# A change to a kernel

A Trainium2 kernel in raw Bass. Each change is traced through the code before it is run; then its result is given, and at the end why.

## The inputs

From the reference program:

~~~python
kernel_name = 'mk_seq_preln_d1_jaxref_r4_45ac32'
~~~

The reference program's inputs, by name, type and shape:

~~~text
L0_attn_x: float32 [2, 2048, 256]
L0_attn_W_B: float32 [16, 256]
L0_attn_W_C: float32 [16, 256]
L0_attn_W_dt1: float32 [64, 256]
L0_attn_W_dt2: float32 [256, 64]
L0_attn_b_dt2: float32 [256]
L0_attn_log_A: float32 [256, 16]
L0_attn_D_skip: float32 [256]
L0_ffn_Wr: float32 [256, 8]
L0_ffn_br: float32 [8]
L0_ffn_W1: float32 [8, 256, 1024]
L0_ffn_b1: float32 [8, 1024]
L0_ffn_W2: float32 [8, 1024, 256]
L0_ffn_b2: float32 [8, 256]
~~~

## The kernel

This version passes the check below. Parts that the changes do not touch are left out, as marked.

~~~python
from contextlib import ExitStack
from itertools import accumulate
import numpy as np
import concourse.bass as bass
from concourse import mybir
F32 = mybir.dt.float32
BF16 = mybir.dt.bfloat16
U32 = mybir.dt.uint32
ALU = mybir.AluOpType
ACT = mybir.ActivationFunctionType
AX = mybir.AxisListType
P = 128
B, T, D = 2, 2048, 256
N = 16
R = 64
E, H = 8, 1024
ROWS = B * T
TC = 512
NC = T // TC
NQ = B * NC
TI = TC // P
KD = D // P
KH = H // P
ITEMS = N * KD
# ... lines 25 to 27 left out
BATCHES = ((0, 4), (4, 7), (7, 8))
NT = NQ * TI
KEPT = [m // N % NC < NC - 1 for m in range(N * NQ)]
KEPT_POOL = [0, *accumulate(k and POOLED[KD * m] for m, k in enumerate(KEPT))]
KEPT_VECTOR = [0, *accumulate(k and not POOLED[KD * m] for m, k in enumerate(KEPT))]
POOL_PAIRS = [m for m in range(N * NQ) if POOLED[KD * m]]
HALF = P // 2
BAND = 2 * (HALF + 1)
NR, NA, NH, NHC, NCS, NW, NB = 3, 4, 8, 8, 3, 4, 6
CBD = 2 * N + R
CS = 32
FULL = ROWS // P
SPLIT = (27, 29, 31, 33)
MT = FULL + len(SPLIT)
ENTRIES = FULL + 2 * len(SPLIT)
ROUND = float(3 * 2 ** 22)
SURE = -(-(BATCHES[0][1] * TC - E * (P - 1)) // P)
HEAD = 12
LOOPED = 24
LEVELS = BATCHES[0][1] * TI
CAP = ROWS // P
FAR_A, FAR_B = E * CAP, 2 * E * CAP + 1
FAR = float(ROWS)
EPS = 1e-5
SMALL = dict(ident=P, logA=KD * N, wr=KD * CS, umask=1, wcd=KD * CBD, wdt2=D, skip=D, band=HALF + 1, last=1,
             b1=E * KH, tri=P, e_less8=E, e_base=E, tok0=NT, j128=32, tile_no=ENTRIES - SURE, turned=2 * len(SPLIT), br=E)
# ... lines 54 to 56 left out
    OFF[_name] = (_at, _at + _w)
    _at += _w
SW = _at
FIRST = ("xn0", "xn1", "bcd", "brow", "dt2_0", "dt2_1", "vlast")
FIRST_BANK = (1, 0, 1, 0, 1, 0, 1)
SOON = 4
# ... lines 63 to 69 stand in the diff
        at = {1: [("cbt", q)], 3: [("xn0", q + 1), ("xn1", q + 1)], 4: [("bcd_a", q + 1)], 5: [("bcd", q + 1)],
              6: [("brow", q + 1)], 7: [("dt2_0", q + 1)], 10: [("dt2_1", q + 1), ("vlast", q + 1)], 13: [("u_a", q)],
              14: [("u01", q), ("u23", q)]}
        if q:
            at |= {8: [("xnr0", q - 1)], 9: [("xnr1", q - 1)], 11: [("routeT", q - 1)], 12: [("route", q - 1)]}
        if q == BATCHES[0][1] + 1:
            at |= {0: [("rank", BATCHES[0][1] - 1)]}
    else:
        at = {1: [("cbt", q)], 3: [("u_a", q)], 4: [("u01", q), ("u23", q)], 6: [("lists", 0)],
# ... lines 79 to 85 stand in the diff
for _hop in ([(name, 0) for name in FIRST] + [x for q in range(NQ) for _, some in sorted(hops(q).items()) for x in some if x[0] not in PARTS]
             + list(TAIL)):
    _name, _q = _hop
    HOP[_hop] = len(HOP)
    BANK[_hop] = 2 if _hop in LATE else int(_name in ODD) if len(BANK) >= len(FIRST) else FIRST_BANK[len(BANK)]
    BEFORE[_hop], _on[BANK[_hop]] = _on[BANK[_hop]], _hop
    if _name in ("dt2_0", "dt2_1"):
        READ[_hop] = ("dt", KD * _q + int(_name[-1]) + 1)
    elif _name == "route":
        READ[_hop] = ("lg", _q + 1)
    elif _name == "lists":
        READ[_hop] = ("ids", _q + 1)
    elif _name in ("spread", "shift"):
        READ[_hop] = ("spread", _q if _name == "spread" else len(BATCHES))
    elif _name == "turn":
        READ[_hop] = ("xT", 2)
    elif _name == "rank":
        READ[_hop] = ("slot", [b for _, b in BATCHES].index(_q + 1) + 1)
    else:
        _by = "freev" if _name in ("u01", "u23") else "free"
        _read[_by] += 1
        READ[_hop] = (_by, _read[_by])
def wait(eng, sem, value):
    if not (isinstance(value, int) and value <= 0):
        eng.wait_ge(sem, value)
# ... lines 111 to 122 left out
def wait_alone(eng, sem, value, met):
    value = value if isinstance(value, int) else eng.to_reg(value)
    eng.wait_ge(met, 1)
    eng.wait_ge(sem, value)
def expert_tiles(eng, step):
# ... lines 128 to 132 left out
    for t in range(LOOPED, MT):
        step(t, t % 4, t // 4)
def split(t):
    return isinstance(t, int) and t in SPLIT
def entry(t, half=0):
    if not isinstance(t, int):
        return t
    past = sum(x < t for x in SPLIT)
    return FULL + 2 * past + half if split(t) else t - past
def fetched(t):
    return entry(t, int(split(t)))
def build(nc, x, small, w1, w2, b2, out):
    with ExitStack() as ctx:
# ... lines 146 to 160 left out
        ident = col("ident")
# ... lines 162 to 169 left out
        def x_ahead(q):
            half, at = divmod((q - 1) * TI * D, E * H)
# ... lines 172 to 177 left out
        HB, HC, AT, CT = 0, NH, NH + NHC, NH + NHC + NA
# ... lines 179 to 181 left out
        RINGS = (E * KH * D - ring_at) // TC
        CbX = sb("CbX", [P, (CT + NB - RINGS) * TC])
# ... lines 184 to 201 left out
        tail = sb("tail", [P, TI * D])
# ... lines 203 to 206 left out
        hlast = [sb(f"hlast{b}", [P, ITEMS]) for b in range(B)]
# ... lines 208 to 217 left out
        rs = [sb(f"rs{i}", [P, TI]) for i in range(2)]
# ... lines 219 to 231 left out
        runs = [stx[:, 0:E * (LEVELS + 1)]] + [sb(f"run{a}", [P, E * ((b - a) * TI + 1)])[:, :]
                                               for a, b in BATCHES[1:]]
# ... lines 234 to 238 left out
        yo = [CbX[:, i * D:(i + 1) * D] for i in range(4)]
        mrow = [bcds[:, :], mag[:, 0:2 * D], mag[:, 2 * D:4 * D], Csbs[:, H:H + 2 * D]]
        b1c = [sb(f"b1c{i}", [P, KH]) for i in range(4)]
# ... lines 242 to 248 left out
        zeros = tail[:, 0:BAND]
        big = tail[:, 0:TC]
        big2 = tail[:, TC:2 * TC]
# ... lines 252 to 254 left out
        tile_cu = sb("tile_cu", [P, ENTRIES], U32)
        b1d = [sb(f"b1d{i}", [P, KH]) for i in range(len(SPLIT))]
        gsp = [sb(f"gsp{i}", [P, 1], U32) for i in range(len(SPLIT))]
        hs = xnrTs[:, :]
        w2c = row[:, :, :].rearrange("p i d -> p (i d)")
        pairs = tail[:, 256:256 + E]
        ones = tail[:, 264:264 + E]
        odd_at = tail[:, 272:272 + E + 1]
        odd_step = tail[:, 288:288 + E + 1]
        lists_in = z[1][:, HALF:HALF + E * CAP]
        farf = z[1][:, E * CAP:2 * E * CAP]
        ids = sb("ids", [P, FAR_B + 1], U32)
        most = max(b - a for a, b in BATCHES[1:]) * TI
        listed = row[:, 0, 0:E * CAP]
        counts = dts[0][:, 0:E * CAP]
        counted = sb("counted", [P, E * CAP], BF16)
# ... lines 271 to 281 stand in the diff
        bank = [WW[:, i * 512:(i + 1) * 512] for i in range(NW)]
        misc = [ps(f"misc{i}", [P, 512]) for i in range(2)]
        YY = ps("YY", [P, 1024])
        def spot(name, q):
            return (misc[0][:, :], misc[1][:, :], YY[:, 512:1024])[BANK[name, q]]
        def unit(m):
# ... lines 288 to 290 left out
        scratch = misc[1][:, 288:512]
        hps = [WW[:, 0:1024], WW[:, 1024:2048]]
        xTps = YY[:, 0:D]
        yps = misc
# ... lines 295 to 298 left out
        s_b2 = sem("b2_loaded")
# ... lines 300 to 306 left out
        s_pconst = sem("gpsimd_constants_built")
# ... lines 308 to 341 left out
        s_rt = sem("routing_steps")
        s_oh = sem("onehot_ready")
        s_slot = sem("slots_ready")
# ... lines 345 to 351 left out
        s_ids = sem("lists_turned_kept")
# ... lines 353 to 361 left out
        s_gsp = sem("split_indices_ready")
# ... lines 363 to 367 left out
        s_yp = sem("output_product")
        s_yb = sem("residual_with_bias")
        s_yo = sem("output_ready")
# ... lines 371 to 374 left out
        def wait_read(eng, name, q):
            which, count = READ[name, q]
            eng.wait_ge(read_by[which], count)
        @block.sync
        def _(eng):
# ... lines 380 to 391 left out
            def spread_C(m):
# ... lines 393 to 395 left out
                if m >= NB:
                    wait(eng, s_hc, vector_before(last_use(m - NB) + 1))
                    wait(eng, s_Cs, pool_before(last_use(m - NB) + 1))
# ... lines 399 to 430 left out
            def load_lists():
                eng.wait_ge(s_scat, 16 * TI * BATCHES[0][1])
# ... lines 433 to 437 left out
            def refill_rings():
                end = ITEMS * NQ
                for g in range(end - 2 * NHC, end + 4):
                    if g == end - 2:
                        eng.wait_ge(s_wv, end)
                        eng.dma_start(b2_sb[:, 0:band_at], b2[:, 0:band_at]).then_inc(s_b2, 16)
# ... lines 444 to 446 left out
                    if g < end and place(g)[2]:
                        c = place(g)[0] * N + place(g)[1]
                        if c + NB >= N * NQ and CT + c % NB < RINGS:
                            wait(eng, s_hc, vector_before(g + 1))
                            wait(eng, s_Cs, pool_before(g + 1))
# ... lines 452 to 462 left out
            eng.dma_start(b2_sb[:, band_at:], b2[:, band_at:]).then_inc(s_b2, 16)
# ... lines 464 to 471 left out
        def _(eng):
            eng.memset(ones_bf[:, :], 1.0).then_inc(s_pconst, 1)
            eng.memset(zeros, 0.0).then_inc(s_pconst, 1)
            eng.memset(mhalf[:, :], -0.5).then_inc(s_pconst, 1)
            eng.memset(eps[:, :], EPS).then_inc(s_pconst, 1)
            eng.memset(zero[:, :], 0.0).then_inc(s_pconst, 1)
            eng.memset(row[:, 0, 0:KD * P], 0.0).then_inc(s_pconst, 1)
            eng.memset(cbrow[:, :, :], 0.0).then_inc(s_pconst, 1)
            eng.memset(z[1][:, :], FAR).then_inc(s_far, 1)
            eng.wait_ge(s_pconst, 7)
            eng.memset(cbrow[:, :, N:N + 1], 1.0).then_inc(s_pconst, 1)
            eng.wait_ge(s_pconst, 8)
            own = {"n": 0}
            def rstd(which, count):
                eng.wait_ge(s_var[which], count)
                wait(eng, (s_xn, s_xn2)[which], count - 1)
# ... lines 488 to 523 left out
            def make_band(pair):
                q, p = divmod(pair, N // 2)
                wait_read(eng, "brow", q)
                wait(eng, s_wv, 4 * (pair - NR + 1))
                eng.tensor_tensor(bands[pair % NR].rearrange("p i (t s) -> p i t s", s=2),
                                  col("band").unsqueeze(1).unsqueeze(3).to_broadcast([P, TI, HALF + 1, 2]),
                                  brow[q % B][:, :, N + 2 * p:N + 2 * p + 2].unsqueeze(2)
                                  .to_broadcast([P, TI, HALF + 1, 2]), ALU.mult).then_inc(s_R, 1)
            def keep_h(m):
# ... lines 533 to 535 left out
                eng.tensor_tensor(hlast[q % B][:, h * N + n:h * N + n + 2], last_of_pair(m),
                                  vlast[q % B][:, h * N + n:h * N + n + 2], ALU.subtract).then_inc(s_hl, 1)
            def make_hc(g):
# ... lines 539 to 541 left out
                wait(eng, s_y, g - NHC + 1)
                eng.tensor_tensor(hc[g % NHC], hb_of(g), Csb[i % NCS][:, :], ALU.mult).then_inc(s_hcp, 1)
            def enlist(tiles):
                wait_alone(eng, s_slot, 1, s_pconst)
                for k in tiles:
                    eng.indirect_dma_start(
                        out=lists, out_offset=bass.IndirectOffsetOnAxis(ap=slotu[:, k:k + 1], axis=0),
                        in_=col("tok0", k, k + 1), in_offset=None).then_inc(s_scat, 16)
            def emit(q):
                b, first, last = q % B, q == 0, q == NQ - 1
                for n in range(N):
# ... lines 553 to 577 left out
                    if last and n in (8, 10, 13):
                        t = (8, 10, 13).index(n)
                        gather(t, t, 0)
                        b1_copy(t, t)
            def gather(t, u, r):
                if isinstance(t, int) and t in (0, SURE):
                    eng.wait_ge(s_ids, 1 if t == 0 else 2)
                    eng.wait_ge(s_store, 16 * (BATCHES[0][1] if t == 0 else NQ))
# ... lines 586 to 596 stand in the diff
                    out=mrow[u], out_offset=None, in_=token_rows[0:listed, :],
                    in_offset=bass.IndirectOffsetOnAxis(ap=index[:, :], axis=0),
                    bounds_check=listed - 1, oob_is_err=False).then_inc(s_row[u], 16)
            def b1_copy(t, u):
                wait(eng, s_g, t - 3)
                if split(t):
                    e = eng.value_load(tile_eu[0:1, bass.ds(entry(t, 1), 1)], min_val=0, max_val=E - 1)
                    eng.tensor_copy(b1d[SPLIT.index(t)][:, :], sm[:, bass.ds(e * KH + OFF["b1"][0], KH)])
                e = eng.value_load(tile_eu[0:1, bass.ds(entry(t), 1)], min_val=0, max_val=E - 1)
                eng.tensor_copy(b1c[u][:, :], sm[:, bass.ds(e * KH + OFF["b1"][0], KH)]).then_inc(s_b1, 1)
            def put(t, u):
                wait_alone(eng, s_yo, t + 1, s_pconst)
                eng.indirect_dma_start(
                    out=outrows, out_offset=bass.IndirectOffsetOnAxis(ap=ocol[u][:, :], axis=0),
# ... lines 611 to 613 left out
            eng.tensor_tensor(sg0[:, :], ve[0][:, :], rs[0][:, :], ALU.mult).then_inc(s_sg, 1)
            for pair in range(2):
                make_band(pair)
            row_products(0, 0)
            start_ahead(1, 1, SOON + 1)
            for q in range(NQ):
                emit(q)
            if pooled(ITEMS * NQ - 1):
# ... lines 622 to 632 stand in the diff
                eng.wait_ge(s_out[u], 16 * ((MT - u + 3) // 4))
        @block.scalar
        def _(eng):
            eng.preload_act_table_set("natural_log_exp_and_others")
            eng.wait_ge(s_small, 16)
            eng.activation(negA[:, :], col("logA"), ACT.Exp).then_inc(s_Ae, 1)
            def evac(name, q):
# ... lines 640 to 643 left out
                elif name == "bcd":
                    wait(eng, s_crow, 16 * q)
                    eng.activation(bcd[0:CBD, :], source[0:CBD, :], ACT.Copy).then_inc(s_free, 1)
                elif name == "brow":
                    eng.activation(brow[b], source[:, 0:TI * 2 * N].rearrange("p (i n) -> p i n", n=2 * N),
                                   ACT.Copy).then_inc(s_free, 1)
                elif name in ("dt2_0", "dt2_1"):
                    h = int(name[-1])
                    eng.activation(mag[:, h * TC:(h + 1) * TC], source[:, :], ACT.Abs).then_inc(s_pab, 1)
                elif name == "vlast":
                    eng.activation(vlast[b][:, :], source[:, 0:KD * N], ACT.Copy).then_inc(s_free, 1)
                elif name == "cbt":
                    eng.activation(cbt, source[:, 0:P], ACT.Copy).then_inc(s_free, 1)
                elif name == "routeT":
                    eng.activation(routed, source[:, 0:P], ACT.Copy).then_inc(s_free, 1)
                elif name in ("xnr0", "xnr1"):
                    eng.activation(xnrT[int(name[-1])], source[:, :], ACT.Copy).then_inc(s_free, 1)
            def soft_exp(q, h):
                part = slice(h * TC, (h + 1) * TC)
                eng.wait_ge(s_pab, KD * q + h + 1)
                eng.activation(mag[:, part], mag[:, part], ACT.Exp, scale=-1.0).then_inc(s_pms, 1)
            def soft_log(q, h):
                part = slice(h * TC, (h + 1) * TC)
                eng.wait_ge(s_pms, KD * q + h + 1)
                eng.activation(mag[:, part], mag[:, part], ACT.Ln, bias=1.0).then_inc(s_pm, 1)
            def norm1(q, tiles, rs, nm):
                for i in tiles:
                    ins = eng.activation(xin[q % B][:, i, :], xin[q % B][:, i, :], ACT.Identity,
                                         scale=rs[:, i:i + 1], bias=nm[:, i:i + 1])
                if TI - 1 in tiles:
                    ins.then_inc(s_xn, 1)
            def norm2(q, tiles):
                if 0 in tiles:
                    eng.wait_ge(s_rs[1], q + 1)
                for i in tiles:
                    ins = eng.activation(row[:, i, 0:D], row[:, i, D:2 * D], ACT.Identity,
                                         scale=rs[1][:, i:i + 1], bias=nm[1][:, i:i + 1])
                if TI - 1 in tiles:
                    ins.then_inc(s_xn2, 1)
            def copy_C(g):
# ... lines 684 to 686 left out
                wait(eng, s_hcp, i - NCS + 1)
                eng.activation(Csb[i % NCS][:, :], Cb[m % NB], ACT.Copy, scale=invA[:, h * N + n:h * N + n + 1])\
                   .then_inc(s_Cs, 1)
            def exp_a(g):
# ... lines 691 to 695 left out
                wait(eng, s_h, g - NA + 1)
# ... lines 697 to 726 left out
            def copy_first_W1():
                eng.wait_ge(s_ids, 1)
# ... lines 729 to 731 left out
                for h in range(KD):
                    ins = eng.activation(w1c[0][h], w1_sb[:, h, bass.ds(e * H, H)], ACT.Copy)
                ins.then_inc(s_w1c0, 1)
# ... lines 735 to 753 left out
            def gelus(t, u):
                eng.wait_ge(s_b1, t + 1)
                wait(eng, s_yp, t - 1)
                if split(t):
                    for c in range(2):
                        eng.wait_ge(s_hh, 2 * SPLIT.index(t) + c + 1)
# ... lines 760 to 784 left out
        def _(eng):
# ... lines 786 to 789 left out
            def fill(name, q):
                b = q % B
                if name == "u_a":
# ... lines 793 to 797 left out
                    for k in range(2):
                        mm = u_product(k, q)
                    mm.then_inc(s_ua, 1)
# ... lines 801 to 807 left out
                if name in ("xn0", "xn1"):
# ... lines 809 to 812 left out
                    for i in range(TI):
                        mm = eng.transpose(to[:, i * P:(i + 1) * P], xin[b][:, i, h * P:(h + 1) * P], ident)
                elif name in ("bcd_a", "bcd"):
                    h = int(name == "bcd")
                    wait_read(eng, f"xn{h}", q)
                    mm = eng.matmul(to[0:CBD, :], col("wcd", h * CBD, (h + 1) * CBD), xnT[h],
# ... lines 819 to 821 left out
                elif name == "brow":
                    wait_read(eng, "bcd", q)
                    for i in range(TI):
                        mm = eng.transpose(to[:, i * 2 * N:(i + 1) * 2 * N], bcd[0:2 * N, i * P:(i + 1) * P],
                                           ident[0:2 * N, 0:2 * N])
                elif name in ("dt2_0", "dt2_1"):
                    h = int(name[-1])
                    wait_read(eng, "bcd", q)
                    mm = eng.matmul(to[:, :], col("wdt2", h * P, (h + 1) * P)[0:CBD + 1, :], bcd[:, :], start=True,
                                    stop=True)
                elif name == "vlast":
                    eng.wait_ge(s_cb, 2 * q + 2)
                    for h in range(KD):
                        mm = eng.matmul(to[:, h * N:(h + 1) * N], xin[b][:, TI - 1, h * P:(h + 1) * P], blast[:, :],
                                        start=True, stop=True)
                elif name == "cbt":
                    eng.wait_ge(s_cb, 2 * q + 1)
                    mm = eng.transpose(to[:, 0:P], cbrow[:, :, :].rearrange("p i n -> p (i n)"), ident)
                elif name in ("u01", "u23"):
                    eng.wait_ge(s_ua, q + 1)
                    mm = u_product(2 + int(name == "u23"), q)
                elif name in ("xnr0", "xnr1"):
                    h = int(name[-1])
                    eng.wait_ge(s_xn2, q + 1)
                    for i in range(TI):
                        mm = eng.transpose(to[:, i * P:(i + 1) * P], row[:, i, h * P:(h + 1) * P], ident)
                elif name == "route":
                    wait_read(eng, "routeT", q)
                    mm = eng.transpose(to[:, 0:P], routed, ident)
                elif name == "routeT":
                    wait_read(eng, "xnr1", q)
                    for h in range(KD):
                        for i in range(TI):
                            mm = eng.matmul(to[CS * i:CS * (i + 1), 0:P], col("wr", h * CS, (h + 1) * CS),
                                            xnrT[h][:, i * P:(i + 1) * P], start=(h == 0), stop=(h == KD - 1))
                elif name == "rank":
                    batch = READ[name, q][1] - 1
# ... lines 859 to 861 left out
                    eng.wait_ge(s_oh, batch + 1)
                    eng.matmul(to[:, 0:tiles * E], tri_bf[:, :], chosen, start=True, stop=True)
                    mm = eng.matmul(totals[:, 1:, :], ones_bf[:, :], onehot[:, 0:tiles, :], start=True, stop=True)
                elif name == "lists":
                    eng.wait_ge(s_lists, 16 * (q + 1))
                    for i in range(E * CAP // P):
                        mm = eng.transpose(to[:, i * P:(i + 1) * P], lists_in[:, i * P:(i + 1) * P], ident)
                elif name == "spread":
                    tiles = (BATCHES[q][1] - BATCHES[q][0]) * TI
                    done = (BATCHES[q][0] - BATCHES[1][0]) * TI
                    for j in range(tiles):
                        eng.wait_ge(s_mark, done + j + 1)
                        for part in range(2):
                            mm = eng.matmul(to[:, 0:E * CAP], mark_p[j][:, part, :], mark_c[j],
                                            start=(j == 0 and part == 0), stop=(j == tiles - 1 and part == 1))
                elif name == "shift":
                    wait_read(eng, "spread", 2)
                    mm = eng.matmul(to[HALF:P, 0:E * CAP], ident[0:HALF, 0:HALF], listed[0:HALF, :],
                                    start=True, stop=True)
                elif name == "turn":
                    for t in range(2):
                        eng.wait_ge(s_row[t], 16)
                        for h in range(KD):
                            mm = eng.transpose(to[:, t * D + h * P:t * D + (h + 1) * P], mrow[t][:, h * P:(h + 1) * P],
                                               ident)
                mm.then_inc(s_full, 1)
            def make_w(m, part):
# ... lines 889 to 892 left out
                def product(r, k, at=0, width=BAND, start=False):
                    rows = slice(HALF * r, HALF * r + HALF)
# ... lines 895 to 897 left out
                if part == 0:
# ... lines 899 to 909 left out
                    product(1, 1, at=2 * HALF, width=2).then_inc(s_wf, 1)
                else:
# ... lines 912 to 915 left out
                    product(1, 1, width=2 * HALF).then_inc(s_wv, 2)
            def add_y(g):
# ... lines 918 to 927 left out
                if j == 0:
                    wait(eng, s_z, 2 * q)
                for i in range(TI):
                    at = i * D + h * P
                    mm = eng.matmul(YY[:, at:at + P], hc[g % NHC][:, i * P:(i + 1) * P], ident, is_transpose=True,
                                    start=(j == 0 and i % 2 == 0), stop=(j == ITEMS - 1), skip_group_check=True)
                mm.then_inc(s_y, 1)
            def emit(q):
                at = hops(q)
                for n in range(N):
                    m = N * q + n
                    for hop in at.get(n, ()):
                        fill(*hop)
# ... lines 941 to 948 left out
            eng.wait_ge(s_pconst, 2)
# ... lines 950 to 956 left out
            for name in FIRST[:-1]:
                if name == "bcd":
                    fill("bcd_a", 0)
                fill(name, 0)
                if name == "xn1":
                    eng.wait_ge(s_const, 2)
                    for h in range(KD):
                        mm = eng.transpose(YY[:, h * P:(h + 1) * P], invA4[:, h].rearrange("p k n -> p (k n)"), ident)
                    mm.then_inc(s_skip, 1)
            for part in range(2):
                for m in range(2):
                    make_w(m, part)
            fill(FIRST[-1], 0)
            for q in range(NQ):
                emit(q)
            def turn_x(t, u, r):
                eng.wait_ge(s_row[u], 16 * (r + 1))
                if isinstance(t, int) and t == 2:
                    eng.wait_ge(s_z, 2 * NQ)
                wait(eng, s_xT, t)
# ... lines 977 to 986 stand in the diff
                        if pooled(g):
                            eng.wait_ge(s_h, g + 1)
                        else:
                            eng.wait_ge(s_hc, vector_before(g) + 1)
                if isinstance(t, int) and t == 0:
                    eng.wait_ge(s_w1c0, 1)
# ... lines 993 to 995 left out
                wait(eng, s_g, t - 1)
                if split(t):
                    e = eng.value_load(tile_eu[0:1, bass.ds(entry(t), 1)], min_val=0, max_val=E - 1)
                    for c in range(2):
                        for h in range(KD):
                            for half, w1_cols in enumerate((w1_sb[:, h, bass.ds(e * H + c * 512, 512)],
                                                            w1c[u % 2][h][:, c * 512:(c + 1) * 512])):
                                rows = slice(HALF * half, HALF * half + HALF)
                                b = h * P + HALF * half
                                mm = eng.matmul(hps[u % 2][rows, c * 512:(c + 1) * 512], xT[u % 2][:, b:b + HALF],
                                                w1_cols, start=(h == 0), stop=(h == KD - 1), skip_group_check=True)
                        mm.then_inc(s_hh, 1)
                    return
                for j in (j for part in parts for j in range(part * KH // 2, (part + 1) * KH // 2)):
                    for h in range(KD):
                        mm = eng.matmul(hps[u % 2][:, j * P:(j + 1) * P], w1c[u % 2][h][:, j * P:(j + 1) * P],
                                        xT[u % 2][:, h * P:(h + 1) * P],
                                        start=(h == 0), stop=(h == KD - 1))
                    if j % 4 == 3:
                        mm.then_inc(s_hps, 1)
            def turn_hidden(t, u):
                for j in range(KH):
                    if j % 4 == 0:
                        eng.wait_ge(s_hs, 2 * SPLIT.index(t) + j // 4 + 1)
# ... lines 1020 to 1031 stand in the diff
                eng.wait_ge(s_g, t + 1)
                wait(eng, s_yo, t - 1)
                if split(t):
                    for j in range(KH):
                        for half, w2_cols in enumerate((w2_sb[:, bass.ds(e * KH * D + j * D, D)],
                                                        w2c[:, j * D:(j + 1) * D])):
                            rows = slice(HALF * half, HALF * half + HALF)
                            a = j * P + HALF * half
                            mm = eng.matmul(yps[u % 2][rows, 0:D], hT[u % 2][:, a:a + HALF], w2_cols,
# ... lines 1041 to 1051 stand in the diff
            def step(t, u, r):
                if not (isinstance(t, int) and (t + 1 >= MT or t in (1, 2))):
                    hidden(t + 1, (u + 1) % 4)
                if not (isinstance(t, int) and (t + 2 >= MT or t == 1)):
                    turn_x(t + 2, (u + 2) % 4, r + (u + 2) // 4)
                if isinstance(t, int) and t == 0:
                    hidden(2, 2)
                    fill(*TAIL[0])
                    turn_x(3, 3, 0)
# ... lines 1061 to 1077 stand in the diff
            expert_tiles(eng, step)
        @block.vector
        def _(eng):
            own = {"ln": 0, "rt": 0, "tab": 0}
            sems = {"ln": s_ln, "rt": s_rt, "tab": s_tab}
            def done(ins, kind):
                ins.then_inc(sems[kind], 1)
# ... lines 1085 to 1089 left out
            def aggregate(which, count):
                wait(eng, (s_xn, s_xn2)[which], count)
                wait_alone(eng, s_ln, own["ln"], s_x)
                for i in range(TI):
                    ins = eng.bn_aggr(mv[which][:, i, :], st[which][:, i * 6:(i + 1) * 6])
                ins.then_inc(s_var[which], 1)
# ... lines 1096 to 1099 left out
            def count():
# ... lines 1101 to 1106 left out
            count()
# ... lines 1108 to 1110 left out
            for i in range(2):
                ins = eng.tensor_scalar(xin[0][:, i, :], xin[0][:, i, :], rs[0][:, i:i + 1], nm[0][:, i:i + 1], ALU.mult,
                                        ALU.add)
            ins.then_inc(s_xnv, 1)
# ... lines 1115 to 1120 left out
            eng.wait_ge(s_pconst, 6)
# ... lines 1122 to 1143 left out
            def keep_h(g):
# ... lines 1145 to 1147 left out
                eng.tensor_tensor(hlast[q % B][:, h * N + n:h * N + n + 2], unit(g // 2)[:, 1022:1024],
                                  vlast[q % B][:, h * N + n:h * N + n + 2], ALU.subtract).then_inc(s_hlv, 1)
            def make_hc(g):
# ... lines 1151 to 1154 left out
                wait(eng, s_y, g - NHC + 1)
                eng.scalar_tensor_tensor(hc[g % NHC], w_of(g), invA[:, h * N + n:h * N + n + 1],
                                         Cb[m % NB], ALU.mult, ALU.mult).then_inc(s_hc, 1)
            def dt_add(q, h):
                eng.wait_ge(s_pm, KD * q + h + 1)
                part = slice(h * TC, (h + 1) * TC)
                eng.scalar_tensor_tensor(dts[q % B][:, part], spot(f"dt2_{h}", q)[:, :], 0.0, mag[:, part], ALU.max,
# ... lines 1162 to 1166 left out
            def u_times_x(q, which):
                name = ("u01", "u23")[which]
                eng.wait_ge(s_full, HOP["u23", q] + 1)
                if which == 0:
                    wait(eng, s_z, 2 * q)
# ... lines 1172 to 1175 left out
                for i in range(2):
                    k = which + 2 * i
                    ins = eng.scalar_tensor_tensor(tail[:, k * D:(k + 1) * D], spot(name, q)[:, i * D:(i + 1) * D],
                                                   std_of(q, k), xin[q % B][:, k, :], ALU.add, ALU.mult)
                ins.then_inc(s_freev, 1)
            def finish_rows(q, which):
                eng.wait_ge(s_y, ITEMS * (q + 1))
                wait_read(eng, "u23", q)
                wait(eng, s_store, 16 * q)
                for k in range(2 * which, 2 * which + 2):
                    ins = eng.scalar_tensor_tensor(row[:, k, D:2 * D], YY[:, k * D:(k + 1) * D], mean_of(q, k),
                                                   tail[:, k * D:(k + 1) * D], ALU.add, ALU.add)
                ins.then_inc(s_z, 1)
# ... lines 1189 to 1192 left out
            def logits(q):
                rows, mine = spot("route", q), lg[:, q * TI:(q + 1) * TI, :]
                top = rows[:, 256:256 + TI]
                eng.wait_ge(s_full, HOP["route", q] + 1)
                done(eng.tensor_tensor(mine, rows[:, 0:P].rearrange("p (i e) -> p i e", e=CS)[:, :, 0:E],
                                       col("br").unsqueeze(1).to_broadcast([P, TI, E]), ALU.add), "rt")
                done(eng.tensor_reduce(top, mine, AX.X, ALU.max), "rt")
                eng.tensor_tensor(mine, mine, top.unsqueeze(2).to_broadcast([P, TI, E]), ALU.subtract)\
                   .then_inc(s_lg, 1)
            def choose(batch, part):
# ... lines 1203 to 1211 stand in the diff
                if part == 0:
                    wait_read(eng, *(("u01", q1), ("u01", q1), ("route", NQ - 1))[batch])
                    eng.wait_ge(s_pe, q1)
                    done(eng.tensor_reduce(top, mine, AX.X, ALU.add), "rt")
                    done(eng.reciprocal(top, top), "rt")
                elif part == 1:
                    done(eng.tensor_tensor(mine, mine, over_e(top), ALU.mult), "rt")
                    done(eng.tensor_reduce(top, mine, AX.X, ALU.max), "rt")
                elif part == 2:
                    done(eng.tensor_tensor(found, mine, over_e(top), ALU.is_equal), "rt")
                    done(eng.tensor_tensor(found, found, less8, ALU.mult), "rt")
                else:
                    done(eng.tensor_reduce(top, found, AX.X, ALU.min), "rt")
                    eng.tensor_tensor(onehot[:, 0:tiles, :], over_e(top), less8, ALU.is_equal).then_inc(s_oh, 1)
            def place_tokens(batch, parts=(0, 1)):
                q0, q1 = BATCHES[batch]
                tiles = (q1 - q0) * TI
                ranks = spot("rank", q1 - 1)
# ... lines 1230 to 1232 left out
                before = col("e_base").unsqueeze(2) if batch == 0 else run[batch - 1][:, :, (q0 - BATCHES[batch - 1][0]) * TI:(q0 - BATCHES[batch - 1][0]) * TI + 1]
                if 0 in parts:
                    eng.wait_ge(s_full, HOP["rank", q1 - 1] + 1)
# ... lines 1236 to 1239 left out
                    done(eng.tensor_tensor_scan(runs[batch], keep,
                                                ranks[:, 128:128 + (tiles + 1) * E], 0.0, ALU.mult, ALU.add), "rt")
                if 1 not in parts:
                    return
                done(eng.tensor_tensor(slot, slot, run[batch][:, :, 0:tiles].rearrange("p e i -> p i e"), ALU.add), "rt")
                done(eng.tensor_tensor(slot, slot, onehot[:, 0:tiles, :], ALU.mult), "rt")
                done(eng.tensor_reduce(slotf, slot, AX.X, ALU.add), "rt")
                if batch == 0:
# ... lines 1248 to 1254 left out
                eng.wait_ge(s_slot, batch + 1)
            def mark(batch, some):
                row_at, column = where[:, 0, :], where[:, 1, :]
                for j in some:
                    k = BATCHES[batch][0] * TI + j
# ... lines 1260 to 1265 left out
            def join(batch):
                if batch == 1:
                    eng.wait_ge(s_ids, 1)
                    eng.wait_ge(s_store, 16 * NQ)
                    wait_read(eng, "xnr1", NQ - 1)
                    done(eng.tensor_copy(listed, ids[:, 0:E * CAP]), "rt")
                else:
                    eng.wait_ge(s_spread, 1)
                eng.wait_ge(s_full, HOP["spread", batch] + 1)
                eng.tensor_tensor(listed, listed, spot("spread", batch)[:, 0:E * CAP], ALU.subtract)\
                   .then_inc(s_spread, 1)
            def first_table(step):
                part = misc[1]
# ... lines 1279 to 1307 left out
                else:
# ... lines 1309 to 1311 left out
                    eng.tensor_tensor(tile_cu[:, 0:SURE], tc, kth, ALU.add).then_inc(s_first, 1)
            def keep_ids():
                eng.wait_ge(s_full, HOP["lists", 0] + 1)
                eng.tensor_copy(ids[:, 0:E * CAP], spot("lists", 0)[:, 0:E * CAP]).then_inc(s_ids, 1)
# ... lines 1316 to 1371 left out
            def aggregate_ahead(k0, k1):
                wait_alone(eng, s_ln, own["ln"], s_x)
                for k in range(k0, k1):
                    ins = eng.bn_aggr(mvx[:, k, :], stx[:, k * 6:(k + 1) * 6])
                ins.then_inc(s_varx, 1)
# ... lines 1377 to 1379 left out
            eng.wait_ge(s_pconst, 8)
# ... lines 1381 to 1385 left out
            def copy_W1(t, u):
                wait(eng, s_hps, 2 * t - 2)
                e = eng.value_load(tile_eu[0:1, bass.ds(fetched(t), 1)], min_val=0, max_val=E - 1)
                for h in range(KD):
                    c = eng.tensor_copy(w1c[u % 2][h], w1_sb[:, h, bass.ds(e * H, H)])
                c.then_inc(s_w1c, 1)
            def copy_W2(t):
                i = SPLIT.index(t)
                if i:
                    eng.wait_ge(s_yp, SPLIT[i - 1] + 1)
                else:
                    eng.wait_ge(s_store, 16 * NQ)
                    wait_read(eng, "xnr1", NQ - 1)
                e = eng.value_load(tile_eu[0:1, bass.ds(entry(t, 1), 1)], min_val=0, max_val=E - 1)
                eng.tensor_copy(w2c, w2_sb[:, bass.ds(e * KH * D, KH * D)]).then_inc(s_w2c, 1)
            def copy_xT(t, u):
                eng.wait_ge(s_xTp, t - 1)
                wait(eng, s_hps, 2 * t - 2)
                eng.tensor_copy(xT[u % 2], xTps).then_inc(s_xT, 1)
# ... lines 1405 to 1421 left out
            def last_table():
# ... lines 1423 to 1432 left out
                done(eng.scalar_tensor_tensor(g1, cnt.unsqueeze(2).to_broadcast([P, E, 32]), float(-HALF),
# ... lines 1434 to 1451 left out
                done(eng.tensor_scalar(tile_cu[:, SURE:FULL], tc[:, 0:FULL - SURE], float(FAR_A), None, ALU.min), "tab")
                done(eng.tensor_scalar(tile_eu[:, SURE:FULL], te[:, 0:FULL - SURE], float(E - 1), None, ALU.min), "tab")
            def halves_table():
                slots = 2 * len(SPLIT)
                cnt = ntok[:, :]
                te, tc = tile_e[:, FULL - SURE:ENTRIES - SURE], tile_c[:, FULL - SURE:ENTRIES - SURE]
                over, index = tail[:, 304:305], tail[:, 312:312 + slots]
                oe, oc = tail[:, 320:320 + slots], tail[:, 328:328 + slots]
                turned = tail[:, 336:336 + slots]
# ... lines 1461 to 1470 left out
                done(eng.scalar_tensor_tensor(index, over.to_broadcast([P, slots]), -2.0, col("tile_no", 0, slots),
# ... lines 1472 to 1476 left out
                done(eng.tensor_tensor(g4, odd_at.unsqueeze(1).to_broadcast([P, slots, E + 1]),
                                       index.unsqueeze(2).to_broadcast([P, slots, E + 1]), ALU.is_le), "tab")
                done(eng.tensor_reduce(oe, g4[:, :, 1:E + 1], AX.X, ALU.add), "tab")
                done(eng.tensor_tensor(g5, g4, odd_step.unsqueeze(1).to_broadcast([P, slots, E + 1]), ALU.mult), "tab")
                done(eng.tensor_reduce(oc, g5, AX.X, ALU.add), "tab")
                done(eng.tensor_tensor(turned, g4[:, :, 0], col("turned"), ALU.mult), "tab")
                done(eng.tensor_tensor(oc, oc, turned, ALU.add), "tab")
                done(eng.scalar_tensor_tensor(tc, te, float(E), tc, ALU.is_lt, ALU.mult), "tab")
# ... lines 1485 to 1498 stand in the diff
                if split(t):
                    eng.tensor_tensor(yo[u][0:HALF, :], mrow[u][0:HALF, D:2 * D], b2_sb[0:HALF, bass.ds(e * D, D)], ALU.add)
                    e = eng.value_load(tile_eu[0:1, bass.ds(entry(t, 1), 1)], min_val=0, max_val=E - 1)
                    eng.tensor_tensor(yo[u][HALF:P, :], mrow[u][HALF:P, D:2 * D], b2_sb[HALF:P, bass.ds(e * D, D)], ALU.add)\
                       .then_inc(s_yb, 1)
# ... lines 1504 to 1514 stand in the diff
                    place_tokens(1)
                    mark(1, range(0, 6))
                    logits(NQ - 1)
# ... lines 1518 to 1544 stand in the diff
    from concourse.bass_utils import run_bass_kernel_spmd
    a = {k.removeprefix("L0_"): np.asarray(v) for k, v in inputs.items()}
    def halves(w):
        return w.reshape(KD, P, -1).transpose(1, 0, 2).reshape(P, -1)
    f = np.float32
    one = np.arange(P)
# ... lines 1551 to 1557 left out
    band = np.zeros((P, HALF + 1), f)
    band[one, one % HALF] = 1.0
    band[one, one % HALF + 1] = -1.0
    parts = dict(
        ident=np.eye(P, dtype=f), logA=halves(a["attn_log_A"]),
# ... lines 1563 to 1565 left out
        b1=a["ffn_b1"].reshape(E, KH, P).transpose(2, 0, 1).reshape(P, -1),
# ... lines 1567 to 1572 left out
        tile_no=np.tile(np.concatenate([np.arange(FULL - SURE), FULL - SURE + np.arange(2 * len(SPLIT)) // 2])
                        .astype(f), (P, 1)),
        turned=np.tile((np.arange(2 * len(SPLIT)) % 2 * (FAR_A + 1)).astype(f), (P, 1)),
        br=np.tile(a["ffn_br"], (P, 1)))
    assert list(parts) == list(SMALL)
    arrays = {
        "x_in": np.ascontiguousarray(a["attn_x"]),
        "small_in": np.ascontiguousarray(np.concatenate(list(parts.values()), axis=1)),
        "w1_in": np.ascontiguousarray(
            a["ffn_W1"].reshape(E, KD, P, H).transpose(2, 1, 0, 3).reshape(P, KD, E * H)),
        "w2_in": np.ascontiguousarray(
            a["ffn_W2"].reshape(E, KH, P, D).transpose(2, 0, 1, 3).reshape(P, E * KH * D)),
# ... lines 1585 to 1593 left out
~~~

## The check

Each version is built for the chip and then run in the instruction-level simulator with its race detector on. The run must end, and the outputs must be finite and agree with the reference within bounds. A version can fail by a data race, a semaphore race, a deadlock, NaN or inf, wrong values, a read of memory that it has not written, or a refusal by the build. The simulator fills memory that was never written with NaN and refuses most reads of bytes that still belong to an earlier tile. The race detector takes semaphore waits and drains, with what follows from them, as order. Queue order serves between TensorE's matmuls and transposes, except in the row-tile case below; on another engine it does not order a compute instruction's write after an earlier compute instruction's read, whatever the distance. It also counts as data races, when nothing orders them, two engines on one PSUM bank and 32-partition quadrant, reads included; two matmuls from different row tiles of one tiling mode into one bank and quadrant; and two Pool instructions in which different Q7 cores both read or both write the same 16 partitions, the cores being counted from each operand's start partition. A wait on an engine's compute instruction covers its earlier compute instructions. Most reads of SBUF or PSUM bytes last written under another tensor's name are refused, padding included.

## Change 1, to the kernel above

~~~diff
--- before.py
+++ after.py
@@ -63,7 +63,7 @@
 ODD = ("u01", "xn0", "bcd", "dt2_0", "dt2_1", "rank", "spread")
 PARTS = ("bcd_a", "u_a")
 UNEVACUATED = ("u01", "u23", "route", "rank", "lists", "spread", "shift", "turn") + PARTS
-LATE = (("xnr0", NQ - 1), ("xnr1", NQ - 1), ("routeT", NQ - 1), ("route", NQ - 1), ("rank", NQ - 1), ("spread", 2),
+LATE = (("xnr0", NQ - 1), ("xnr1", NQ - 1), ("routeT", NQ - 1), ("route", NQ - 1), ("spread", 1), ("rank", NQ - 1), ("spread", 2),
         ("shift", 0))
 def hops(q):
     if q + 1 < NQ:
@@ -79,7 +79,7 @@
               8: [("xnr0", q - 1)], 9: [("xnr1", q - 1)], 10: [("routeT", q - 1)], 11: [("route", q - 1)],
               13: [("turn", 0)]}
     return at
-TAIL = (("rank", BATCHES[1][1] - 1),) + LATE[:4] + (("spread", 1),) + LATE[4:]
+TAIL = (("rank", BATCHES[1][1] - 1),) + LATE
 HOP, BANK, BEFORE, READ = {}, {}, {}, {}
 _read = {"free": 0, "freev": 0}
 _on = [None, None, None]
@@ -271,11 +271,11 @@
         where = sb("where", [P, 3, most])
         lane = sb("lane", [P, 1])
         spare = sm[:, OFF["wcd"][0]:OFF["skip"][1]]
-        kept = [(spare[:, 0:P], spare[:, P:2 * P]), (spare[:, 2 * P:3 * P], spare[:, 3 * P:4 * P]),
+        kept = [(spare[:, 0:P], spare[:, P:2 * P]), (spare[:, 2 * P:3 * P], spare[:, 3 * P:4 * P]), (spare[:, 4 * P:5 * P], z[1][:, P:2 * P]),
                 (brow[0][:, :, :].rearrange("p i n -> p (i n)"), brow[1][:, :, :].rearrange("p i n -> p (i n)")),
                 (cbrow[:, :, :].rearrange("p i n -> p (i n)"), z[1][:, TC - P:TC])]
         lent = [(some[:, 2 * i * P:(2 * i + 1) * P], some[:, (2 * i + 1) * P:(2 * i + 2) * P])
-                for some in (CbX, tail) for i in range(4)]
+                for some, least in ((CbX, 1), (tail, 0)) for i in range(least, 4)]
         mark_p = [p.bitcast(BF16).rearrange("p (a c) -> p a c", c=P) for p, _ in kept + lent]
         mark_c = [c.bitcast(BF16) for _, c in kept + lent]
         WW = ps("WW", [P, NW * 512])
@@ -586,11 +586,14 @@
                 listed = BATCHES[0][1] * TC if isinstance(t, int) and t < SURE else ROWS
                 if split(t):
                     index = gsp[SPLIT.index(t)]
-                    wait_alone(eng, s_gsp, 1, s_pconst)
+                    wait_alone(eng, s_gsp, SPLIT.index(t) + 1, s_pconst)
                 else:
                     index = gcol[u]
                     c = eng.value_load(tile_cu[0:1, bass.ds(entry(t), 1)], min_val=0, max_val=FAR_A)
-                    wait(eng, s_yo, t - 3)
+                    if isinstance(t, int) and t == 4:
+                        eng.wait_ge(s_yb, 1)
+                    else:
+                        wait(eng, s_yo, t - 3)
                     eng.tensor_copy(index[:, :], ids[:, bass.ds(c, 1)]).then_inc(s_gcol, 1)
                     wait_alone(eng, s_gcol, entry(t) + 1, s_pconst)
                 eng.indirect_dma_start(
@@ -622,11 +625,13 @@
                 make_hc(ITEMS * NQ - 1)
             eng.wait_ge(s_hcp, POOL_BEFORE[-1])
             def step(t, u, r):
-                if not (isinstance(t, int) and t + 3 >= MT):
+                if not (isinstance(t, int) and (t + 3 >= MT or t == 1)):
                     gather(t + 3, (u + 3) % 4, r + (u + 3) // 4)
                     b1_copy(t + 3, (u + 3) % 4)
                 if isinstance(t, int) and t == 0:
                     rstd(1, NQ)
+                    gather(4, 0, 1)
+                    b1_copy(4, 0)
                 put(t, u)
             expert_tiles(eng, step)
             for u in range(4):
@@ -977,10 +982,6 @@
                 for h in range(KD):
                     mm = eng.transpose(xTps[:, h * P:(h + 1) * P], mrow[u][:, h * P:(h + 1) * P], ident)
                 mm.then_inc(s_xTp, 1)
-            def keep_warm(count):
-                for i in range(count):
-                    eng.matmul(misc[0][:, 256:256 + P], ident, ident, is_transpose=True, start=True, stop=True,
-                               skip_group_check=True)
             def hidden(t, u, parts=(0, 1)):
                 if isinstance(t, int) and t < 2:
                     for g in range(ITEMS * NQ - NW + 2 * t, ITEMS * NQ - NW + 2 * t + 2):
@@ -1020,12 +1021,10 @@
                     mm = eng.transpose(hps[u % 2][:, j * P:(j + 1) * P], hs[:, j * P:(j + 1) * P], ident)
                     if j % 4 == 3:
                         mm.then_inc(s_hps, 1)
-            def outputs(t, u):
+            def outputs(t, u, parts=(0, 1)):
                 if isinstance(t, int) and t == 0:
                     eng.wait_ge(s_w2a, 16 * 4)
                     eng.wait_ge(s_w2b, 16 * RINGS)
-                if isinstance(t, int) and t == 1:
-                    wait_read(eng, "spread", 1)
                 e = eng.value_load(tile_eu[0:1, bass.ds(entry(t), 1)], min_val=0, max_val=E - 1)
                 if split(t):
                     eng.wait_ge(s_w2c, SPLIT.index(t) + 1)
@@ -1041,11 +1040,12 @@
                                             start=(j == 0), stop=(j == KH - 1), skip_group_check=True)
                     mm.then_inc(s_yp, 1)
                     return
-                for j in range(KH):
+                for j in (j for part in parts for j in range(part * KH // 2, (part + 1) * KH // 2)):
                     mm = eng.matmul(yps[u % 2][:, 0:D], hT[u % 2][:, j * P:(j + 1) * P],
                                     w2_sb[:, bass.ds(e * KH * D + j * D, D)],
                                     start=(j == 0), stop=(j == KH - 1))
-                mm.then_inc(s_yp, 1)
+                if 1 in parts:
+                    mm.then_inc(s_yp, 1)
             hidden(0, 0)
             for g in range(ITEMS * NQ - 4, ITEMS * NQ):
                 add_y(g)
@@ -1061,17 +1061,19 @@
                     for part in range(2):
                         fill(*TAIL[1 + part])
                         hidden(3, 3, (part,))
-                    for hop in TAIL[3:5]:
-                        fill(*hop)
-                        keep_warm(6)
-                outputs(t, u)
-                if isinstance(t, int) and t == 0:
-                    fill("spread", 1)
+                    fill("routeT", NQ - 1)
+                    outputs(0, 0, (0,))
+                    fill("route", NQ - 1)
+                    outputs(0, 0, (1,))
+                else:
+                    outputs(t, u)
                 if split(t + 1):
                     turn_hidden(t + 1, (u + 1) % 4)
                 if isinstance(t, int) and t == 1:
+                    fill("spread", 1)
+                if isinstance(t, int) and t == 2:
                     fill("rank", NQ - 1)
-                if isinstance(t, int) and t == 2:
+                if isinstance(t, int) and t == 3:
                     fill("spread", 2)
                 if isinstance(t, int) and t == 4:
                     fill("shift", 0)
@@ -1203,9 +1205,8 @@
                 q0, q1 = BATCHES[batch]
                 tiles = (q1 - q0) * TI
                 mine = lg[:, q0 * TI:q1 * TI, :]
-                free = scratch if batch + 1 < len(BATCHES) else YY[:, 800:1024]
-                top = free[:, 0:tiles]
-                found = free[:, 64:64 + tiles * E].rearrange("p (i e) -> p i e", e=E)
+                top, found = (scratch[:, 0:tiles], scratch[:, 64:64 + tiles * E]) if batch + 1 < len(BATCHES) else (rs[0][:, :], hlast[1][:, :])
+                found = found.rearrange("p (i e) -> p i e", e=E)
                 less8 = col("e_less8").unsqueeze(1).to_broadcast([P, tiles, E])
                 def over_e(ap):
                     return ap.unsqueeze(2).to_broadcast([P, tiles, E])
@@ -1485,14 +1486,14 @@
                 done(eng.scalar_tensor_tensor(te, te, float(E), te, ALU.is_lt, ALU.mult), "tab")
                 done(eng.tensor_tensor(tile_cu[:, FULL:], tc, oc, ALU.add), "tab")
                 done(eng.scalar_tensor_tensor(tile_eu[:, FULL:], oe, float(E - 1), te, ALU.min, ALU.add), "tab")
-            def split_indices():
-                eng.wait_ge(s_ids, 2)
-                for i, t in enumerate(SPLIT):
-                    for half, rows in enumerate((slice(0, HALF), slice(HALF, P))):
-                        c = eng.value_load(tile_cu[0:1, bass.ds(entry(t, half), 1)], min_val=0, max_val=FAR_B)
-                        ins = eng.tensor_copy(gsp[i][rows, :], ids[rows, bass.ds(c, 1)])
+            def split_indices(i):
+                if i == 0:
+                    eng.wait_ge(s_ids, 2)
+                for half, rows in enumerate((slice(0, HALF), slice(HALF, P))):
+                    c = eng.value_load(tile_cu[0:1, bass.ds(entry(SPLIT[i], half), 1)], min_val=0, max_val=FAR_B)
+                    ins = eng.tensor_copy(gsp[i][rows, :], ids[rows, bass.ds(c, 1)])
                 ins.then_inc(s_gsp, 1)
-            def finish(t, u, r):
+            def residual(t, u, r):
                 e = eng.value_load(tile_eu[0:1, bass.ds(entry(t), 1)], min_val=0, max_val=E - 1)
                 wait(eng, s_out[u], 16 * r)
                 eng.tensor_copy(ocol[u][:, :], (gsp[SPLIT.index(t)] if split(t) else gcol[u])[:, :])
@@ -1504,11 +1505,12 @@
                 else:
                     eng.tensor_tensor(yo[u], mrow[u][:, D:2 * D], b2_sb[:, bass.ds(e * D, D)], ALU.add)\
                        .then_inc(s_yb, 1)
+            def add_outputs(t, u):
                 eng.wait_ge(s_yb, t + 1)
                 eng.wait_ge(s_yp, t + 1)
                 eng.tensor_tensor(yo[u], yo[u], yps[u % 2][:, 0:D], ALU.add).then_inc(s_yo, 1)
             def step(t, u, r):
-                if not (isinstance(t, int) and (t + 2 >= MT or t < 2)):
+                if not (isinstance(t, int) and (t + 2 >= MT or t < 3)):
                     copy_W1(t + 2, (u + 2) % 4)
                     copy_xT(t + 2, (u + 2) % 4)
                 if isinstance(t, int) and t == 0:
@@ -1518,27 +1520,33 @@
                     mark(1, range(6, 12))
                     for part in range(4):
                         choose(2, part)
+                elif isinstance(t, int) and t == 1:
+                    copy_W1(4, 0)
+                    copy_xT(4, 0)
                     join(1)
-                if isinstance(t, int) and t == 0:
-                    eng.wait_ge(s_b2, 16 * 2)
-                finish(t, u, r)
+                    residual(t, u, r)
+                else:
+                    residual(t, u, r)
+                add_outputs(t, u)
                 if split(t + 2):
                     copy_W2(t + 2)
-                if isinstance(t, int) and t == 1:
+                if isinstance(t, int) and t == 2:
                     place_tokens(2)
                     mark(2, range(TI))
-                if isinstance(t, int) and t == 2:
+                if isinstance(t, int) and t == 3:
                     last_table()
                     join(2)
-                if isinstance(t, int) and t == 3:
+                if isinstance(t, int) and t == 4:
                     halves_table()
-                if isinstance(t, int) and t == 4:
+                if isinstance(t, int) and t == 5:
                     eng.wait_ge(s_gcol, SURE)
                     eng.wait_ge(s_full, HOP["shift", 0] + 1)
                     eng.tensor_copy(ids[HALF:P, FAR_A + 1:FAR_B], spot("shift", 0)[HALF:P, 0:E * CAP])
                     eng.tensor_copy(ids[:, 0:E * CAP], listed).then_inc(s_ids, 1)
-                if isinstance(t, int) and t == 5:
-                    split_indices()
+                if isinstance(t, int) and 6 <= t < 6 + len(SPLIT):
+                    split_indices(t - 6)
+            eng.wait_ge(s_b2, 16 * 2)
+            residual(0, 0, 0)
             expert_tiles(eng, step)
 def kernel(**inputs):
     import concourse.bacc as bacc
~~~

### Trace

1. Hunks in order.
 - `LATE` takes `("spread", 1)`, so that hop's bank changes from 1 (`misc[1]`) to 2 (`YY[:, 512:1024]`).
 - `TAIL` is rank 6, then `LATE`.
 - `kept` gains `spare[4P:5P]` and `z[1][P:2P]`; `lent` drops `CbX` columns 0:256.
 - `gather`: split gathers wait for `s_gsp` i+1; gather 4 waits for `s_yb` 1.
 - Pool runs gather 4 and `b1_copy(4, 0)` in step 0.
 - `keep_warm` goes.
 - `outputs` takes parts and loses `wait_read(eng, "spread", 1)`.
 - PE moves: spread 1 after outputs 1, rank 7 to step 2, spread 2 to step 3.
 - `choose(2)` scratch moves from YY to `rs[0]` and `hlast[1]`.
 - `split_indices(i)` is spread over steps 6 to 9.
 - `finish` splits into `residual` and `add_outputs`; residual 0 runs before the steps; Vector's tail work moves one step later.

2. Mark buffers. Batch 1 has (7-4)*4 = 12 tiles. `kept` now has 5 pairs, `lent` has 3 from CbX and 4 from tail: 12. `yo[0]` is `CbX[:, 0:256]`, exactly the dropped pair, so residual 0 may write it before the marks. `yo[1]`..`yo[3]` overlap marks, but residual 1 follows `join(1)`, which waits for `s_full` of spread 1, after PE has read every mark.

3. The new pair. `spare` is wcd 192 + wdt2 256 + skip 256 = 704 columns, so 512:640 fits and lies in skip. Skip's readers are left out; the old pairs reached column 512, already 64 columns into skip. `z[1][128:256]` lies in `lists_in` (64:320), whose visible reader is the PE "lists" fill; `keep_ids` on Vector waits for that fill's `s_full`. Shapes: [P,128] fp32 becomes 256 bf16, as `mark_c` needs.

4. `choose(2)`: tiles = 4, so `rs[0]` [P,4] and `hlast[1]` [P,32] = 4*8 fit. Is `hlast[1]` still wanted? `KEPT` is false for q=7, and index q % 2 = 1 was last kept at q=5 for use at q=6. `rs[0]` serves the first norm, whose last group is far back. Both are SBUF, legal for Vector.

5. Gather 4 and slot 0. It overwrites `gcol[0]` and `mrow[0]`. Residual 0 reads both (`ocol` copy and the b2 add) before `.then_inc(s_yb, 1)`; a wait on that increment covers the earlier copy. PE's "turn" read of `mrow[0]` is ahead of the copy to `xT`, whose call is left out. The 4th `mrow` use gives `s_row[0]` 32, which `turn_x(4, 0, 1)` awaits.

6. Deadlock? Vector step 1 waits for `s_xTp` 3, i.e. `turn_x(4)`, at PE step 2. Before it PE does outputs 1 and spread 1. Spread 1 needs 12 marks and the reader of its bank's predecessor, route 7 (`s_lg` 8): all Vector step 0. `turn_x(4)` needs `s_xT` 4, from copies before the steps. Then `join(1)` frees rank 7 at PE step 2. Vector step 5 waits for `s_gcol` 9 (SURE = ceil(1032/128) = 9): gather 8 is in Pool step 5 and needs `s_yo` 5, from Vector step 4. Gather 9 in Pool step 6 needs `s_ids` 2, from Vector step 5. Split gathers start at Pool step 24, long after step 9. The printed waits form no cycle.

7. `s_b2` 32 before residual 0: the second b2 load waits for `s_wv` end, from PE's main loop. No dependence on Vector's steps is printed.

8. The removed `wait_read(eng, "spread", 1)`. What did it carry? It stood ahead of outputs 1, which writes `yps[1]` = `misc[1][:, 0:256]` with start at j=0. READ for spread 1 is `s_spread` 1, raised by Vector's `join(1)`. In the old stream `join(1)` followed `place_tokens(1)` and the marks, so the wait also covered every earlier Vector read of `misc[1]`.

9. Who else uses `misc[1]` there? Rank 6 (`TAIL[0]`) is not in `LATE` and is in `ODD`, so its bank is 1. PE fills it in step 0: `to[:, 0:tiles * E]`, columns 0:96, with totals beside it. Vector reads it in `place_tokens(1)`: the scan takes `ranks[:, 128:128 + (tiles + 1) * E]`, columns 128:232. Its READ is ("slot", 2). The next hop in bank 1 used to be spread 1, whose fill and explicit outputs wait protected this bank; now none follows.

10. Does any wait between rank 6 and outputs 1 on PE imply that `place_tokens(1)` has read? The PE order is: rank 6, `turn_x(3)`, xnr0, hidden 3 part 0, xnr1, hidden 3 part 1, routeT, outputs 0 half, route, outputs 0 half, outputs 1.
 - `turn_x(3)`: `s_row[3]` and `s_xT` 3.
 - hidden 3: `s_g` 2, plus copies for tile 3. Vector's step 0 begins with `place_tokens(1)` and holds no copies, and step 1 copies only tile 4, so tile 3's copies are issued before it.
 - xnr0, xnr1, routeT, route: ACT evacuations in bank 2; xnr0 is that bank's first hop.
 - outputs 0: `s_w2a`, `s_w2b`, `s_g` 1, and `s_yo` -1, skipped.
 - outputs 1: `s_g` 2, and `wait(eng, s_yo, t - 1)` with value 0, skipped.

11. Could `s_g` 2 imply it through ACT, if the route-7 exponential came before gelus 1? No: hidden 3 waits for `s_g` 2 and precedes the route fill on PE, so gelus 1 must finish without logits 7. Could Pool carry it? `rstd(1, NQ)` needs the norm statistics, which no line of Vector's step 0 produces; gather 3 and `b1_copy(3)` do not name `s_slot`. The PE wait that does cover step 0's marks, in spread 1, is issued after outputs 1.

12. So outputs 1 writes `misc[1]` with no semaphore order after Vector's scan of `misc[1]` columns 128:232. The written 0:256 overlaps the read bytes, and the bank and quadrants are shared. In time the read may come earlier, but the Trainium skill on PSUM bank collisions says TensorE writes and VectorE reads of one bank × quadrant need a semaphore. The left-out lines of `fill` and the DMA refills could only help by an unseen wait that covers the slot steps.

13. Other banks: spread 1 in `YY[:, 512:1024]` follows route (`s_lg` 8), and rank 7 follows `join(1)`. `outputs(0)` in two halves keeps `misc[0]` to itself, with route in YY.

14. Weighing: buffers, counts and progress hold. The one open fault is the bank-1 hazard between Vector's `place_tokens(1)` and PE's outputs 1, uncovered by the removed wait. The race detector is expected to report it on order alone, early in the expert phase.

Verdict before the run: it fails with a data race (chance of passing: 21 in 100).

### Result

The version failed with a data race.

~~~text
PsumBankConflict: PSUM bank conflict (core 0): PE WRITE(misc1) and the earlier DVE READ(misc1) both use PSUM bank 5, partitions 0-31, and nothing orders them: the earlier instruction is DVE instruction #635 and engine PE is only synchronized with DVE instructions through #622.
Prior Instruction I-13615 : DVE TensorScalarPtr wait:S[routing_steps]>=49 out=[dt.float32@where_set:[[36, 128], [1, 12]]] in=[dt.float32@where_set+12:[[36, 128], [1, 12]], -128, dt.float32@misc1_set+288:[[512, 128], [1, 12]]] op0=AluOpType.mult reverse0=False op1=AluOpType.add reverse1=False apply_transpose=False is_tensor_scalar_addr=False is_scalar_tensor_tensor=True is_tensor_tensor_scan=False negate_second_output=False  update:S[slots_ready]++1
Current Instruction I-8902 :  PE Matmult out=[dt.float32@misc1_set:[[512, 128], [1, 256]]] in=[dt.float32@w2_sb_set:R[PE_tmp_8900][[16384, 128], [1, 256]], dt.float32@dt1_set:[[1024, 128], [1, 128]]] start_tensor_calc=True stop_tensor_calc=False tile_size=(128, 128) tile_position=(0, 0) 
~~~

## Trying a fix

Steps 8 to 12 found this. DVE #635 is `place_tokens(1)`'s last `misc1` read (columns 288:300, `slots_ready`); PE, synchronized through #622, writes columns 0:256 in outputs 1. Slot 2 must be awaited there. Moving spread 2 behind outputs 3 likely bares `place_tokens(2)` alike; slot 3 covers that.

~~~diff
--- before.py
+++ after.py
@@ -1026,4 +1026,6 @@
                     eng.wait_ge(s_w2a, 16 * 4)
                     eng.wait_ge(s_w2b, 16 * RINGS)
+                if isinstance(t, int) and t in (1, 3):
+                    wait_read(eng, "rank", BATCHES[(t + 1) // 2][1] - 1)
                 e = eng.value_load(tile_eu[0:1, bass.ds(entry(t), 1)], min_val=0, max_val=E - 1)
                 if split(t):
~~~

Slot 2 follows every `misc[1]` read of `place_tokens(1)`, and rank 6 is already filled. Slot 3 needs rank 7, filled at the end of PE step 2, and `add_outputs(2)`, which needs only outputs 2; neither wait closes a cycle. What remains is a second race that the first report hid, perhaps in the reused SBUF (`hlast[1]`, `CbX`, skip) whose other users are left out. Chance of passing: 77 in 100.

The patched version passed the check.

The run confirms the order from slot 2 to outputs 1; the patched version was not run on a chip. That wait cures the fault and keeps the moves. The slot 3 wait guesses at left-out lines: none printed puts `place_tokens(2)` in `misc[1]`. The slot 3 wait gives up overlap of outputs 3 with `place_tokens(2)`. "needs only outputs 2" is false: `add_outputs(2)` also waits for `s_yb` 3, from `residual(2)`.

## Why change 1 failed

Before the change, `wait_read(eng, "spread", 1)` ahead of `outputs(1)` waited for `join(1)`, which Vector issued after `place_tokens(1)`, so it covered the scratch reads as well as the scan. The old fill of spread 1, in PE step 0, came before outputs 1 as well and waited for batch 1's marks, which Vector makes after `place_tokens(1)`. The change both deleted the wait and moved that fill behind outputs 1, so neither orders the reads before the write.

The deciding rule is in the Trainium skill, on the page about PSUM: two engines on one bank and quadrant need order, even at different bytes. On a chip an overlap raises `PSUM_COLLISION` and can corrupt the read. No run shown tells whether the two overlap in time.

The trace in hindsight. The trace's forecast was right, by the right cause. Steps 8 to 12 decided it: the deleted wait, bank 1 after rank 6, and no other wait on PE.

One clause of step 5 is false: "The 4th `mrow` use gives `s_row[0]` 32". It is the second gather into `mrow[0]`: tile 0 gives 16, tile 4 gives 32. Step 10 is wrong to list route among the ACT evacuations: it stands in `UNEVACUATED` and is read by Vector's `logits`. Its fill waits for ACT's read of routeT, so the step's conclusion holds.

Step 12 named the scan of columns 128:232. The message names a scratch read instead, so the scan's own conflict stays unshown.

Step 12's doubt about an unseen wait is settled by the message. The patched version settles, for the simulator and with its two waits in place, the progress and buffer questions of steps 2 to 7. Steps 3, 5 and 6 rested partly on left-out readers and copies.

To carry over. When a PSUM hop moves to another bank, and its waits are deleted or moved later, list every read of the old bank that those waits also covered, scratch columns included, and find what else orders each before the next access there by another engine.
